# A change to a kernel

A Trainium2 kernel in raw Bass. Each change is traced through the code before it is run; then its result is given, and at the end why.

## The inputs

From the reference program:

~~~python
kernel_name = 'mk_xattn_ffn_d2_seqx_r8_188b6d'
~~~

The reference program's inputs, by name, type and shape:

~~~text
x: float32 [4, 256, 256]
itok_BxS_13_99985: int32 [4, 256]
ctx_2048: float32 [4, 256, 256]
L0_ffn_Wq: float32 [256, 256]
L0_ffn_Wk: float32 [256, 256]
L0_ffn_Wv: float32 [256, 256]
L0_ffn_Wo: float32 [256, 256]
L0_ffn_w_ln1: float32 [256]
L0_ffn_w_ln2: float32 [256]
L0_ffn_Wr: float32 [8, 256]
L0_ffn_Wg: float32 [8, 512, 256]
L0_ffn_Wu: float32 [8, 512, 256]
L0_ffn_Wd: float32 [8, 256, 512]
L1_xattn_w: float32 [256]
L1_xattn_u: float32 [256]
L1_ffn_w1: float32 [1024, 256]
L1_ffn_w2: float32 [256, 1024]
~~~

## The kernel

This version passes the check below. Parts that the changes do not touch are left out, as marked.

~~~python
import concourse.bass as bass
from concourse import mybir
from contextlib import ExitStack
def mixed_block_kernel(nc, x, ids, ctx_t, wqkv_t, wo_t, wr_t, wexp, ln1, ln2, ln2_col, decay, decay_row, bonus, w1_t, w2_t, out):
    F = mybir.dt.float32
    R = mybir.dt.float32r
    BF = mybir.dt.bfloat16
    I32 = mybir.dt.int32
    U32 = mybir.dt.uint32
    ALU = mybir.AluOpType
    ACT = mybir.ActivationFunctionType
    AX = mybir.AxisListType.X
    P = 128
# ... lines 14 to 16 left out
    NT = N // P
    B = 4
    S = N // B
    TB = S // P
    NE_A = ctx_t.shape[1]
    H = 16
    HD = D // H
# ... lines 24 to 35 left out
    with ctx:
        base = ctx.enter_context(ExitStack())
        def sb(scope, name, shape, dt=F):
# ... lines 39 to 115 left out
        xn_b = sb(scope_q, "xn_b", [P, 2, D])
        scope_q.close()
        yc = sb(base, "yc", [P, YB, 2, D])
        hc = sb(base, "hc", [P, 2, D])
# ... lines 120 to 129 left out
        w1_raw = we_hi[:, WE:WE + KC * F1].bitcast(F)
        w2_raw = we_hi[:, WE + KC * F1:WE + KC * F1 + FC * D].bitcast(F)
# ... lines 132 to 150 left out
        v_aug = sb(scope_b, "v_aug", [P, 2, TB, H, 2 * HD])
        junk = sb(scope_b, "junk", [P, 4, 3 * P], BF)
        negmax = sb(scope_b, "negmax", [P, 2, TB, H])
# ... lines 154 to 159 left out
        q_pack = (q_pack0, q_pack2, q_pack1, q_pack0)
        k_pack = (k_pack0, k_pack2, k_pack1, k_pack0)
# ... lines 162 to 204 left out
        bank = [ctx.enter_context(nc.psum_tensor(f"bank{i}", [P, 512], F)) for i in range(8)]
        qk_dram = nc.dram_tensor("qk_dram", (B, 2, 2, P, KC * S), F, kind="Internal").ap()
        xn_dram = nc.dram_tensor("xn_dram", (N, D), F, kind="Internal").ap()
        y_dram = nc.dram_tensor("y_dram", (NSLOT * P, D), F, kind="Internal").ap()
# ... lines 209 to 215 left out
        consts = sem("consts")
# ... lines 217 to 240 left out
        a_u_in = sem("a_u_in")
# ... lines 242 to 245 left out
        a_lo2_in = sem("a_lo2_in")
# ... lines 247 to 250 left out
        a_y_in = sem("a_y_in")
        a_x = sem("a_x")
        b_xn = sem("b_xn")
        b_tr = sem("b_tr")
# ... lines 255 to 259 left out
        pack_in = [sem(f"pack_in{b}") for b in range(B)]
        pack_ones = sem("pack_ones")
        b_v = sem("b_v")
        b_vaug = sem("b_vaug")
        s_done = sem("s_done")
        max_done = sem("max_done")
# ... lines 266 to 312 left out
        c_ev = sem("c_ev")
        c_pq = sem("c_pq")
        c_ytr = sem("c_ytr")
        c_ln = sem("c_ln")
        c_guess = sem("c_guess")
        d_inv_h = sem("d_inv_h")
        d_inv_g = sem("d_inv_g")
        d_deq_h = sem("d_deq_h")
        d_hr = sem("d_hr")
        d_htr = sem("d_htr")
        d_htc = sem("d_htc")
        d_up = sem("d_up")
        d_gelu = sem("d_gelu")
        d_gr = sem("d_gr")
        d_gtr = sem("d_gtr")
        d_gtc = sem("d_gtc")
        d_down = sem("d_down")
        d_out = sem("d_out")
        out_done = [sem(f"out_done{i}") for i in range(2)]
# ... lines 332 to 350 stand in the diff
            b, hp = m // HP, m % HP
            return b - 1 if b >= 1 and hp == at else None
        def quad_at(m):
            g = m // 2 - 1
            return g if m % 2 == 0 and 0 <= g < NP // 2 else None
        KEY_BANK = [4, 5, 7, 3]
        EXP_BANK = [6, 2, 6, 2]
        def values_of(b):
            return ctx_sb[:, :, b * S:(b + 1) * S]
        def wo_turned(m, k):
            return hc[:, m, k * P:(k + 1) * P]
        def keys_of(b):
            return bank[KEY_BANK[b]][:, :].rearrange("p (k t) -> p k t", k=KC)
        @block.sync
        def _(sp):
            xv = x.rearrange("(i p) d -> p i d", p=P)
            sp.dma_start(x_sb[:, 0:2, :], xv[:, 0:2, :]).then_inc(in_x[0], 16)
            sp.dma_start(ctx_sb[:, :, :], ctx_t.rearrange("(k p) e f -> p k (e f)", p=P)).then_inc(in_ctx, 16)
            sp.dma_start(ids_sb[:, :], ids).then_inc(in_small, 16)
            sp.dma_start(x_sb[:, 2:NT, :], xv[:, 2:NT, :]).then_inc(in_x[1], 16)
            for dst, src in ((ln1_sb, ln1), (ln2_row, ln2.to_broadcast([P, D])), (ln2_sb, ln2_col), (decay_sb, decay), (w_row, decay_row), (bonus_sb, bonus)):
                sp.dma_start(dst[:, :], src).then_inc(in_small, 16)
            sp.dma_start(wqkv[:, :, :], wqkv_t.rearrange("(k p) n -> p k n", p=P)).then_inc(in_attn_w, 16)
            sp.dma_start(wo[:, :, :], wo_t.rearrange("(k p) n -> p k n", p=P)).then_inc(in_attn_w, 16)
            sp.dma_start(wr[:, :, :], wr_t.rearrange("(k p) n -> p k n", p=P)).then_inc(in_attn_w, 16)
            sp.dma_start(w1_raw.rearrange("p (k n) -> p k n", k=KC), w1_t.rearrange("k p n -> p k n")).then_inc(in_ffn_w, 16)
            sp.dma_start(w2_raw.rearrange("p (k n) -> p k n", k=FC), w2_t.rearrange("k p n -> p k n")).then_inc(in_ffn_w, 16)
            def load_expert(e):
                r = e % RING
                sp.dma_start(we_lo[:, r * WE:(r + 1) * WE].bitcast(F), wexp[e]).then_inc(in_expert[r], 16)
            for e in range(RING - 1):
                load_expert(e)
            def load_pack(b):
                sp.wait_ge(parts_out[b], 32)
# ... lines 385 to 397 stand in the diff
                    sp.dma_start(qk_dram[b, qk].rearrange("l p (k n) -> p l k n", k=KC),
                                 qk_parts[:, qk, :, :, :].bitcast(F)).then_inc(parts_out[b], 16)
# ... lines 400 to 406 stand in the diff
                sp.dma_start(xn_dram[i * P:(i + 1) * P, :], x2_n[:, i % 2, :]).then_inc(xn_out[i % 2], 16)
            store_parts(0)
            load_pack(0)
            store_parts(1)
            load_pack(1)
            store_parts(2)
            store_max(0)
            load_pack(2)
            store_parts(3)
            store_max(1)
            load_pack(3)
            store_max(2)
            for i in range(TB):
                store_x2(i)
            sp.wait_ge(st_done, 2 * H)
            load_expert(RING - 1)
            store_max(3)
            for i in range(TB, 2 * TB):
                store_x2(i)
            for i in range(2 * TB, NT):
                store_x2(i)
            sp.wait_ge(route_pos, 1)
            for e in range(RING, NE):
                done = sp.value_load(incl_i[0:1, e - RING:e - RING + 1], min_val=0, max_val=NSLOT)
                sp.wait_ge(m_y, done + 1)
                load_expert(e)
            for i in range(NT):
                sp.wait_ge(d_out, i + 1)
                sp.dma_start(out[i * P:(i + 1) * P, :], x_out[:, i % 2, :]).then_inc(out_done[i % 2], 16)
            for u in range(2):
                sp.wait_ge(out_done[u], 16 * (NT // 2))
        @block.gpsimd
        def _(pool):
# ... lines 440 to 451 left out
            g.affine_select(out=ident[:, :], in_=ident[:, :], compare_op=ALU.not_equal, fill=1.0,
                            base=0, pattern=[[-1, P]], channel_multiplier=1).then_inc(consts, 1)
# ... lines 454 to 469 left out
            g.iota(thresh[:, :, :], pattern=[[0, NE], [P, NT]], base=0, channel_multiplier=0,
                   allow_small_or_imprecise_dtypes=True)
            g.iota(iota_s[:, :, :], pattern=[[1, NSE], [0, NE]], base=0, channel_multiplier=0,
                   allow_small_or_imprecise_dtypes=True)
            g.iota(tok_no[:, :], pattern=[[P, NT]], base=0, channel_multiplier=1,
                   allow_small_or_imprecise_dtypes=True)
            link(g.iota(t_row[:, :, :], pattern=[[0, KC], [1, S]], base=0, channel_multiplier=0,
                        allow_small_or_imprecise_dtypes=True))
            g.affine_select(out=t_row[:, :, :], in_=t_row[:, :, :], compare_op=ALU.not_equal, fill=0.0,
                            base=-1, pattern=[[1, KC], [0, S]], channel_multiplier=1)
            g.affine_select(out=ident_b[:, :], in_=ident_b[:, :], compare_op=ALU.not_equal, fill=1.0,
                            base=0, pattern=[[-1, P]], channel_multiplier=1)
            g.affine_select(out=earlier[:, :], in_=earlier[:, :], compare_op=ALU.is_gt, fill=0.0,
                            base=0, pattern=[[1, P]], channel_multiplier=-1)
            for c in (0, 2):
                g.affine_select(out=causal_t[:, c * P:(c + 1) * P], in_=causal_t[:, c * P:(c + 1) * P],
                                compare_op=ALU.is_ge, fill=-BIG, base=0, pattern=[[1, P]], channel_multiplier=-1)
            link(g.affine_select(out=causal[:, P:2 * P], in_=causal[:, P:2 * P], compare_op=ALU.is_ge,
                                 fill=-BIG, base=0, pattern=[[-1, P]], channel_multiplier=1))
# ... lines 489 to 494 stand in the diff
                last = g.tensor_scalar(wqkv[:, k, :], wqkv[:, k, :], ln1_sb[:, k:k + 1], 1.0, ALU.mult, ALU.mult)
            last.then_inc(wqkv_scaled, 1)
            for k in range(KC):
                last = g.tensor_scalar(wr[:, k, :], wr[:, k, :], ln2_sb[:, k:k + 1], 1.0, ALU.mult, ALU.mult)
            last.then_inc(wr_scaled, 1)
            for i in range(NT):
                pool.wait_ge(a_y_in, i + 1)
                link(g.tensor_tensor(x_sb[:, i, :], x_sb[:, i, :], a_y[:, i % 2, 0, :], ALU.add))
                g.tensor_tensor(x_sb[:, i, :], x_sb[:, i, :], a_y[:, i % 2, 1, :], ALU.add).then_inc(a_x, 1)
                pool.wait_ge(stats_in[1], i + 1)
                g.tensor_scalar(rs_tmp[:, 1, i, 0:1], mv[:, 1, i, 1:2], EPS, 1.0, ALU.add, ALU.mult)
                link(g.tensor_scalar(rs_tmp[:, 1, i, 1:2], mv[:, 1, i, 1:2], 1.0 + EPS, EPS * EPS, ALU.mult, ALU.add))
                g.tensor_tensor(rs_b[:, i, :], rs_tmp[:, 1, i, 0:2], neghalf[:, :], ALU.pow).then_inc(rstd_in[1], 1)
# ... lines 508 to 513 stand in the diff
                r = e % RING
                hi = we_hi[:, r * WE:(r + 1) * WE]
                lo = we_lo[:, r * WE:(r + 1) * WE]
                pool.wait_ge(in_expert[r], 16 * (e // RING + 1))
                link(g.tensor_scalar(hi, lo.bitcast(F), 1.0, 0.0, ALU.mult, ALU.add))
                g.tensor_tensor(lo, lo.bitcast(F), hi.bitcast(F), ALU.subtract).then_inc(split_done, 1)
            for m in range(NP + HP):
                bt = ep_batch(m, EP_WO)
                if bt is not None:
                    tiles = slice(bt * TB, (bt + 1) * TB)
                    pool.wait_ge(stats_in[2], TB * (bt + 1))
                    link(g.tensor_scalar(rs_tmp[:, 2, tiles, 1], rs_tmp[:, 2, tiles, 1], EPS, 1.0, ALU.add, ALU.mult))
                    g.tensor_tensor(rs[:, 2, tiles], rs_tmp[:, 2, tiles, 1], neghalf[:, :], ALU.pow).then_inc(rstd_in[2], 1)
            pool.wait_ge(route_tok, 1)
            for u in range(2):
                pool.wait_ge(xn_out[u], 16 * (NT // 2))
            for s in range(NSLOT):
                if s >= GATHERS:
                    pool.wait_ge(xg_in[s % GATHERS], 16 * (s // GATHERS))
                g.indirect_dma_start(xg[:, s, :], None, xn_dram,
# ... lines 534 to 550 left out
            def c_times_v(b):
# ... lines 552 to 554 left out
                if b >= 2:
                    pool.wait_ge(c_ytr, TB * (b - 1))
# ... lines 557 to 589 left out
        def _(act):
# ... lines 591 to 617 left out
            def b_high(m):
# ... lines 619 to 622 left out
                a.activation(qk_parts[:, qk, 0, :, :], bank[7][:, :].rearrange("p (k n) -> p k n", k=KC),
                             ACT.Copy, scale=(HD ** -0.5 if qk == 0 else 1.0)).then_inc(b_hi, 1)
# ... lines 625 to 628 left out
            for i in range(NT):
                act.wait_ge(a_u_in, i + 1)
                a.activation(a_sig[:, i % 2, :], a_u[:, i % 2, :], ACT.Silu).then_inc(a_sig_in, 1)
                if i >= 4:
                    b_high(i - 4)
                act.wait_ge(a_tr2, i + 1)
                if i >= 2:
                    act.wait_ge(a_down, 2 * (i - 1))
                a.activation(a_acthi[:, i % 2, :, :].rearrange("p k n -> p (k n)"), bank[5][:, 0:D],
                             ACT.Copy).then_inc(a_hi2_in, 1)
                if i + 1 < NT:
                    a_share(i + 1)
                if i + 2 < NT:
                    a_first(i + 2)
                a_shares2(i)
                if i >= 2:
                    b_turned(i - 2)
            b_high(4)
            b_high(5)
            def v_copy(b):
                act.wait_ge(b_v, b + 1)
# ... lines 650 to 656 stand in the diff
                act.wait_ge(nm_tr, b + 1)
                if b >= 1:
                    act.wait_ge(nm_in[b - 1], 32)
                a.activation(negmax_t[:, :], bank[EP_Z][0:H, 0:S], ACT.Copy, scale=-1.0).then_inc(nm_row, 1)
            act.wait_ge(wo_tr, 1)
            a.activation(hc[:, :, :].rearrange("p m n -> p (m n)"), bank[4][:, :], ACT.Copy).then_inc(wo_turned_in, 1)
            act.wait_ge(wc_mm, 1)
            a.activation(wc[:, :, :].rearrange("p k e -> p (k e)"), bank[5][:, 0:KC * NE], ACT.Copy).then_inc(wc_in, 1)
            nm_copy(0)
            b_turned(6)
            b_turned(7)
            for m in range(NP + HP):
                b, hp = m // HP, m % HP
                if m < NP:
                    for n in (2 * m, 2 * m + 1):
                        act.wait_ge(st_done, n + 1)
                        if n >= E_RING:
                            act.wait_ge(av_done, n - E_RING + 1)
                        a.activation(E_sb[:, n % E_RING, :], bank[4 + n % 2][:, 0:3 * P], ACT.Exp).then_inc(exp_done, 1)
                if m in NM_AT:
                    nm_copy(NM_AT[m])
                if m in P_AT:
                    b_high(P_AT[m])
                bt = ep_batch(m, EP_HT)
                if bt is not None:
# ... lines 682 to 688 stand in the diff
                gidx = quad_at(m)
                if gidx is not None:
                    act.wait_ge(av_done, 4 * (gidx + 1))
                    if gidx >= 4:
                        act.wait_ge(ep_ot, gidx // 4)
                    a.activation(o_t[:, gidx % 4, :], bank[6][:, 0:S], ACT.Copy).then_inc(o_copied, 1)
            act.wait_ge(gate_d, 1)
            a.activation(gate[:, 1, :], gate[:, 0, :], ACT.Exp).then_inc(gate_e, 1)
            def m_xhigh(s):
                act.wait_ge(m_tr, s + 1)
                if s >= 2:
                    act.wait_ge(m_u, s - 1)
                a.activation(xg_hi[:, s % 2, :, :].rearrange("p k n -> p (k n)"), bank[0][:, 0:D],
                             ACT.Copy).then_inc(m_xhi, 1)
            def m_silu(s):
                act.wait_ge(m_g, s + 1)
                a.activation(sil[:, s % 2, :], bank[1 + s % 2][:, :], ACT.Silu).then_inc(m_sil, 1)
            def m_ahigh(s):
                act.wait_ge(m_at, s + 1)
                a.activation(act_hi[:, s % 2, :, :].rearrange("p k n -> p (k n)"), bank[5][:, :],
# ... lines 709 to 732 left out
            def c_exp(b):
                act.wait_ge(c_tr, TB * (b + 1))
                if b >= 2:
                    act.wait_ge(c_ytr, TB * (b - 1))
# ... lines 737 to 791 left out
        def _(dve):
# ... lines 793 to 798 left out
            def stats(kind, i, src):
                link(v.bn_stats(stat6[:, i % 2, :], src))
                v.bn_aggr(mv[:, kind, i, :], stat6[:, i % 2, :]).then_inc(stats_in[kind], 1)
            def normalise(dst, kind, i, src, factor=None):
                return v.tensor_scalar(dst, src, mv[:, kind, i, 0:1],
# ... lines 804 to 816 left out
            for k in range(KC):
                dve.wait_ge(ctx_hi_in, k + 1)
                v.tensor_tensor(ctx_lo[:, k, :], ctx_sb[:, k, :], ctx_hi[:, k, :].bitcast(F), ALU.subtract)\
# ... lines 820 to 834 left out
            def a_low(i):
                dve.wait_ge(a_hi_in, i + 1)
                v.tensor_tensor(a_lo[:, i % 2, :, :].rearrange("p k n -> p (k n)"), bank[4][:, 0:D],
                                a_hi[:, i % 2, :, :].rearrange("p k n -> p (k n)").bitcast(F), ALU.subtract)\
                    .then_inc(a_lo_in, 1)
            def a_select(i):
# ... lines 841 to 848 left out
                last.then_inc(a_u_in, 1)
# ... lines 850 to 855 left out
            def a_low2(i):
                dve.wait_ge(a_hi2_in, i + 1)
                v.tensor_tensor(a_actlo[:, i % 2, :, :].rearrange("p k n -> p (k n)"), bank[5][:, 0:D],
                                a_acthi[:, i % 2, :, :].rearrange("p k n -> p (k n)").bitcast(F), ALU.subtract)\
                    .then_inc(a_lo2_in, 1)
            def a_others(i):
# ... lines 862 to 867 left out
                last.then_inc(a_y_in, 1)
# ... lines 869 to 877 left out
            def b_low(m):
                qk = m % 2
                dve.wait_ge(b_hi, m + 1)
                v.scalar_tensor_tensor(qk_parts[:, qk, 1, :, :], bank[7][:, :].rearrange("p (k n) -> p k n", k=KC),
                                       HD ** -0.5 if qk == 0 else 1.0, qk_parts[:, qk, 0, :, :].bitcast(F),
                                       ALU.mult, ALU.subtract).then_inc(b_lo, 1)
            def quantise(step):
                j = step // 3
                raw, dst = ((w1_raw, w1q), (w2_raw, w2q))[j]
                if step % 3 == 0:
                    link(v.tensor_scalar(raw, raw, wscale[:, j:j + 1], MAGIC, ALU.mult, ALU.add))
                elif step % 3 == 1:
                    link(v.tensor_scalar(raw, raw, MAGIC + 1.0, MAGIC - 1.0, ALU.min, ALU.max))
                else:
                    last = v.tensor_scalar(dst[:, :, :].rearrange("p k n -> p (k n)"), raw, MAGIC, None, ALU.subtract)
                    if j == 1:
                        last.then_inc(w_quant, 1)
            def row_max(m):
                b, h = where(m)
                dve.wait_ge(s_done, m + 1)
                if h == 0 and b >= 2:
                    dve.wait_ge(nm_tr, b - 1)
                for t in range(TB):
                    keys = (t + 1) * P
                    last = v.tensor_tensor_reduce(
                        out=junk[:, m % 4, t * P:t * P + keys], in0=row_banks(m // 2)[h % 2][:, t * P:t * P + keys],
# ... lines 904 to 909 stand in the diff
                stats(0, i, x_sb[:, i, :])
            a_select(0)
            for i in range(4, NT):
                stats(0, i, x_sb[:, i, :])
            for i in range(NT):
                a_gate(i)
                if i + 2 < NT:
# ... lines 917 to 922 stand in the diff
                if i >= 4:
                    b_low(i - 4)
                if i + 1 < NT:
                    a_select(i + 1)
                if i + 2 < NT:
                    a_low(i + 2)
                if i >= 1:
                    b_stats(i - 1)
                if i == 1:
                    dve.wait_ge(in_ffn_w, 32)
                    v.tensor_reduce(wabs[:, 0:1], w1_raw, AX, ALU.add, apply_absolute_value=True)
                    v.tensor_reduce(wabs[:, 1:2], w2_raw, AX, ALU.add, apply_absolute_value=True).then_inc(w_abs_in, 1)
                if i == 2:
                    dve.wait_ge(w_tot, 1)
                    link(v.tensor_scalar(wmean[:, :], bank[7][:, 0:2], 1.0 / (F1 * D), EPS, ALU.mult, ALU.max))
                    v.reciprocal(wscale[:, :], wmean[:, :]).then_inc(w_scale_in, 1)
                if 0 <= i - QUANT_AT < 3:
                    if i == QUANT_AT:
# ... lines 941 to 964 stand in the diff
                tiles = slice(bt * TB, (bt + 1) * TB)
                v.tensor_tensor(logit[:, tiles, :], bank[EP_Z][:, 0:TB * NE].rearrange("p (t e) -> p t e", t=TB),
                                ratio[:, 1, tiles].unsqueeze(2).to_broadcast([P, TB, NE]), ALU.mult).then_inc(ep_bsc, 1)
            def ep_norm(bt):
                dve.wait_ge(ep_ot, bt + 1)
                for t, src in enumerate((bank[EP_X], bank[EP_Y])):
                    o = src[:, :].rearrange("p (h c) -> p h c", h=H)
                    last = v.reciprocal(rden[:, t, :], o[:, :, HD])
                link(last)
                for t, src in enumerate((bank[EP_X], bank[EP_Y])):
                    o = src[:, :].rearrange("p (h c) -> p h c", h=H)
                    v.tensor_tensor(h_tok[:, t, :].rearrange("p (h d) -> p h d", h=H), o[:, :, 0:HD],
                                    rden[:, t, :].unsqueeze(2).to_broadcast([P, H, HD]), ALU.mult).then_inc(ep_h, 1)
            def ep_add(bt):
                dve.wait_ge(ep_wo, TB * (bt + 1))
                tiles = range(bt * TB, (bt + 1) * TB)
                both = res[:, bt * TB:(bt + 1) * TB, :].rearrange("p t d -> p (t d)")
                link(v.tensor_tensor(both, bank[EP_X][:, :], both, ALU.add))
                for i in tiles:
# ... lines 984 to 991 left out
            def ep_rms(bt):
                dve.wait_ge(rstd_in[2], bt + 1)
                for i in range(bt * TB, (bt + 1) * TB):
# ... lines 995 to 998 left out
            def ep_top(bt):
                dve.wait_ge(ep_lg, bt + 1)
                tiles = range(bt * TB, (bt + 1) * TB)
                both = logit[:, bt * TB:(bt + 1) * TB, :].rearrange("p t e -> p (t e)")
                link(v.tensor_tensor(both, bank[EP_Y][:, 0:TB * NE], both, ALU.add))
                for i in tiles:
                    last = v.max(top8[:, i, :], logit[:, i, :])
                link(last)
                for i in tiles:
                    last = v.max_index(top8i[:, i, :], top8[:, i, :], logit[:, i, :])
                last.then_inc(ep_lgc, 1)
            def split_piece(e, j):
                if j == 0:
                    dve.wait_ge(in_expert[e], 16)
                piece = slice(e * WE + j * WE // W_PIECES, e * WE + (j + 1) * WE // W_PIECES)
                link(v.tensor_copy(we_hi[:, piece], we_lo[:, piece].bitcast(F)))
                low = v.tensor_tensor(we_lo[:, piece], we_lo[:, piece].bitcast(F), we_hi[:, piece].bitcast(F),
                                      ALU.subtract)
                if j == W_PIECES - 1:
                    low.then_inc(split_done, 1)
            for m in range(NP + HP):
                for at, piece in ((EP_BASE, ep_scale), (EP_OT, ep_norm), (EP_WO, ep_top), (EP_WO, ep_add),
                                  (EP_RMS, ep_rms)):
                    bt = ep_batch(m, at)
                    if bt is not None and (bt < B - 1 or at < EP_WO or piece is ep_top):
# ... lines 1024 to 1031 stand in the diff
                for e, at in enumerate(SPLIT_AT):
                    if 0 <= m - at < W_PIECES:
                        split_piece(e, m - at)
            dve.wait_ge(ep_lgc, B)
            for c in range(2):
                last = v.tensor_copy(sel_f[:, c, :], top8i[:, :, c])
            link(last)
            for c in range(2):
                last = v.tensor_tensor(onehot[:, c, :, :], iota_e[:, :, :],
                                       sel_f[:, c, :].unsqueeze(2).to_broadcast([P, NT, NE]), ALU.is_equal)
            link(last)
            v.tensor_tensor(picked[:, 0:NT, :], onehot[:, 0, :, :], onehot[:, 1, :, :], ALU.add).then_inc(picked_in, 1)
            dve.wait_ge(ranks, 1)
            counts = bank[1][:, NT * NE:(NT + 1) * NE]
            link(v.tensor_tensor(cmp_e[:, :, :], thresh[:, :, :], counts.unsqueeze(2).to_broadcast([P, NE, NT]),
                                 ALU.is_lt))
            link(v.tensor_reduce(nslot[:, :], cmp_e[:, :, :], AX, ALU.add))
            link(v.tensor_tensor_scan(incl[:, :], nslot[:, :], zero8[:, :], 0.0, ALU.add, ALU.add))
            link(v.tensor_tensor(rowbase[:, :], incl[:, :], nslot[:, :], ALU.subtract))
            link(v.scalar_tensor_tensor(rank[:, :, :], rowbase[:, :].unsqueeze(1).to_broadcast([P, NT, NE]), float(P),
# ... lines 1052 to 1088 left out
            def m_xlow(s):
                dve.wait_ge(m_xhi, s + 1)
                v.tensor_tensor(xg_lo[:, s % 2, :, :].rearrange("p k n -> p (k n)"), bank[0][:, 0:D],
                                xg_hi[:, s % 2, :, :].rearrange("p k n -> p (k n)").bitcast(F), ALU.subtract)\
                    .then_inc(m_xlo, 1)
            def m_alow(s):
                dve.wait_ge(m_ahi, s + 1)
                v.tensor_tensor(act_lo[:, s % 2, :, :].rearrange("p k n -> p (k n)"), bank[5][:, :],
                                act_hi[:, s % 2, :, :].rearrange("p k n -> p (k n)").bitcast(F), ALU.subtract)\
# ... lines 1098 to 1200 left out
        def _(pe):
            t_ = nc.tensor
            def mm3(dst, l_hi, l_lo, r_hi, r_lo, start, stop):
                t_.matmul(dst, l_hi, r_hi, start=start, stop=False)
                t_.matmul(dst, l_hi, r_lo, start=False, stop=False)
                return t_.matmul(dst, l_lo, r_hi, start=False, stop=stop)
            def transpose_d(dst, src, chunks=KC, idt=None):
                for k in range(chunks):
                    last = t_.transpose(dst[:, k * P:(k + 1) * P], src[:, k * P:(k + 1) * P],
# ... lines 1210 to 1217 left out
            def a_first(i):
                pe.wait_ge(a_h_in, i + 1)
                if i == 0:
                    pe.wait_ge(consts, 1)
# ... lines 1222 to 1224 left out
            def a_upper(i, c):
# ... lines 1226 to 1228 left out
                if i >= 1:
                    pe.wait_ge(a_u_in, i)
# ... lines 1231 to 1236 left out
            def a_lower(i, c):
                pe.wait_ge(a_lo2_in, i + 1)
                if i >= 1:
                    pe.wait_ge(a_y01 if c == 0 else a_y_in, i)
                a_product(i, c, a_acthi, a_actlo, bank[2 + c][:, :]).then_inc(a_down, 1)
            def b_turn(i):
                pe.wait_ge(b_xn, i + 1)
                if i >= 1:
                    pe.wait_ge(b_ht, i)
                transpose_d(bank[6], xn_b[:, i % 2, :]).then_inc(b_tr, 1)
            def b_product(n):
                b, qk = n // 2, n % 2
                if n == 0:
                    pe.wait_ge(wqkv_scaled, 1)
                    pe.wait_ge(w_scale_in, 1)
                else:
                    pe.wait_ge(b_lo, n)
                pe.wait_ge(b_ht, TB * (b + 1))
                for m in range(KC):
                    for k in range(KC):
                        last = t_.matmul(bank[7][:, m * S:(m + 1) * S],
# ... lines 1258 to 1263 stand in the diff
                a_upper(0, c)
            for i in range(NT):
                if i + 1 < NT:
                    a_upper(i + 1, 0)
# ... lines 1268 to 1286 stand in the diff
                        last = t_.matmul(bank[EP_X][:, t * D:(t + 1) * D], h_t[:, k, b * S + t * P:b * S + (t + 1) * P],
                                         wqkv[:, k, 2 * D:3 * D], start=(k == 0), stop=(k == KC - 1))
                last.then_inc(b_v, 1)
            def max_rows(b):
                pe.wait_ge(max_done, H * (b + 1))
                if b == 0:
                    pe.wait_ge(b_lo, 6)
                elif b == 1:
                    pe.wait_ge(b_lo, 2 * B)
                else:
                    pe.wait_ge(ep_htc, b - 1)
# ... lines 1298 to 1322 stand in the diff
                    pe.wait_ge(nm_in[b], 32)
                if r >= 1:
                    pe.wait_ge(exp_done, 2 * r)
# ... lines 1326 to 1332 stand in the diff
                    t_.matmul(bank[4 + odd][:, 0:S], k[parts[odd], j, 0:P], q[parts[odd], j, :], start=False, stop=False)
                for odd in range(2):
                    t_.matmul(bank[4 + odd][:, S:S + P], k[parts[odd], j, P:S], q[parts[odd], j, P:S],
                              start=False, stop=True).then_inc(st_done, 1)
            def weighted_values(g):
                b = 4 * g // H
                pe.wait_ge(exp_done, 4 * g + 4)
                if g % 4 == 0:
                    pe.wait_ge(b_vaug, b + 1)
                if g >= 1:
                    pe.wait_ge(o_copied, g)
                dst = bank[6]
                for half in range(TB):
                    for n in range(4 * g, 4 * g + 4):
                        h = n % H
                        r = slice(32 * (n % 4), 32 * (n % 4) + 32)
                        E = E_sb[:, n % E_RING, :]
                        if half == 0:
                            t_.matmul(dst[r, 0:S], v_aug[:, b % 2, 0, h, :], E[:, 0:S], start=True, stop=False)
                        else:
                            t_.matmul(dst[r, P:S], v_aug[:, b % 2, 1, h, :], E[:, S:S + P], start=False, stop=True)\
                                .then_inc(av_done, 1)
            def ep_turn_o(bt):
                pe.wait_ge(o_copied, 4 * (bt + 1))
                pe.wait_ge(b_vaug, min(bt + 2, B))
                if bt >= 1:
                    pe.wait_ge(stats_in[2], TB * bt)
                    pe.wait_ge(ep_lgc, bt)
                for t in range(TB):
                    for gr in range(H // 4):
                        last = t_.transpose(bank[(EP_X, EP_Y)[t]][:, gr * P:(gr + 1) * P], o_t[:, gr, t * P:(t + 1) * P],
                                            ident[:, :])
                last.then_inc(ep_ot, 1)
            def ep_turn_h(bt):
                pe.wait_ge(ep_h, TB * (bt + 1))
                pe.wait_ge(ep_bsc, bt + 1)
                for t in range(TB):
                    last = transpose_d(bank[EP_Z][:, t * D:(t + 1) * D], h_tok[:, t, :])
                last.then_inc(ep_ht, 1)
            def ep_base(bt):
# ... lines 1373 to 1375 left out
                for t in range(TB):
                    for k in range(KC):
                        last = t_.matmul(bank[EP_Z][:, t * NE:(t + 1) * NE],
# ... lines 1379 to 1381 left out
            def ep_logits(bt):
                pe.wait_ge(ep_htc, bt + 1)
                for t in range(TB):
                    for k in range(KC):
                        last = t_.matmul(bank[EP_Y][:, t * NE:(t + 1) * NE], ho_t[:, t, k, :], wc[:, k, :],
                                         start=(k == 0), stop=(k == KC - 1))
                last.then_inc(ep_lg, 1)
            def ep_out(bt, t):
                for k in range(KC):
                    last = t_.matmul(bank[EP_X][:, t * D:(t + 1) * D], ho_t[:, t, k, :], wo[:, k, :],
                                     start=(k == 0), stop=(k == KC - 1))
                last.then_inc(ep_wo, 1)
            def turn_wo():
                pe.wait_ge(a_lo_in, NT)
                for m in range(KC):
                    for k in range(KC):
                        last = t_.transpose(bank[4][:, (m * KC + k) * P:(m * KC + k + 1) * P],
                                            wo[:, k, m * P:(m + 1) * P], ident[:, :])
                last.then_inc(wo_tr, 1)
            def join_weights():
                pe.wait_ge(wr_scaled, 1)
                pe.wait_ge(wo_turned_in, 1)
                pe.wait_ge(a_lo2_in, NT)
                for k in range(KC):
                    for m in range(KC):
# ... lines 1407 to 1426 stand in the diff
                    score_col_pair(m)
                if m in NM_AT:
                    max_rows(NM_AT[m])
                if m in P_AT:
                    b_product(P_AT[m])
                for at, piece in ((EP_BASE, ep_base), (EP_OT, ep_turn_o), (EP_HT, ep_turn_h), (EP_WO, ep_logits)):
                    bt = ep_batch(m, at)
                    if bt is not None:
                        piece(bt)
                bt = ep_batch(m, EP_WO)
                if bt is not None:
# ... lines 1438 to 1444 stand in the diff
                    pe.wait_ge(b_vaug, b + 1)
# ... lines 1446 to 1453 stand in the diff
            pe.wait_ge(picked_in, 1)
            flat = picked[:, :, :].rearrange("p i e -> p (i e)")
            t_.matmul(bank[1][:, 0:(NT + 1) * NE], earlier[:, :], flat, start=True, stop=False)
            for i in range(NT):
                reps = NT - i
                last = t_.matmul(bank[1][:, (i + 1) * NE:(NT + 1) * NE].rearrange("p (i e) -> p i e", i=reps),
                                 ones_b[:, :], picked[:, i:i + 1, :].to_broadcast([P, reps, NE]),
                                 start=False, stop=(i == NT - 1))
            last.then_inc(ranks, 1)
            ep_out(B - 1, 1)
            for n in range(2 * NT):
                c, i = n // NT, n % NT
                if i == 0:
                    pe.wait_ge(route_oh, c + 1)
                last = t_.matmul(bank[2][:, 0:NSE], slot_oh[:, c, i, :], slot_val[:, c, i, :],
                                 start=(n == 0), stop=(n == 2 * NT - 1))
            last.then_inc(route_mm, 1)
            def m_transpose(s):
                pe.wait_ge(xg_in[s % GATHERS], 16 * (s // GATHERS + 1))
                if s >= 1:
# ... lines 1474 to 1529 left out
            def c_keys(i):
                b, tt = i // TB, i % TB
                dst = keys_of(b)
                if tt == 0:
                    t_.matmul(dst, w_row[:, :], t_row[:, :, :], start=True, stop=False)
                pe.wait_ge(c_h, i + 1)
                for k in range(KC):
                    last = t_.matmul(dst[:, k, tt * P:(tt + 1) * P], hc[:, i % 2, k * P:(k + 1) * P], ident[:, :],
                                     start=False, stop=(tt == TB - 1 and k == KC - 1))
                last.then_inc(c_tr, 1)
            def c_result(i):
                b, tt = i // TB, i % TB
# ... lines 1542 to 1546 left out
                cols = slice(tt * P, (tt + 1) * P)
                for j, (st, now) in enumerate(((q_st, e_now), (p_st, e_v))):
                    for k in range(KC):
                        dst = bank[i % 2][:, (1 - j) * D + k * P:(1 - j) * D + (k + 1) * P]
                        t_.matmul(dst, st[:, b, k, cols], ident[:, :], start=True, stop=False)
                        last = t_.matmul(dst, now[:, b % 2, k, cols], ident[:, :], start=False, stop=True)
# ... lines 1553 to 1558 left out
            def d_up_products(i):
                pe.wait_ge(d_htc, i + 1)
                for c in range(2):
                    if i >= 1:
                        pe.wait_ge(d_gelu, 2 * (i - 1) + c + 1)
                    for k in range(KC):
                        last = t_.matmul(bank[2 + c][:, :], q_ht[:, i % 2, k, :], w1q[:, k, c * 512:(c + 1) * 512],
# ... lines 1566 to 1574 left out
            def d_down_products(i):
# ... lines 1576 to 1578 left out
                elif i == 1:
                    pe.wait_ge(stats_in[4], NT - 1)
                for j in range(FC):
                    last = t_.matmul(bank[7 - i % 2 * 7][:, 0:D], q_gt[:, i % 2, j, :], w2q[:, j, :],
# ... lines 1583 to 1607 left out
def kernel(**inputs):
# ... lines 1609 to 1613 left out
    P, D = 128, 256
# ... lines 1615 to 1623 left out
    odd, dim = np.divmod(odd_dim, hd)
    spread = (2 * (jj * (D // P) + chunk) + odd) * hd + dim
# ... lines 1626 to 1654 left out
~~~

## The check

Each version is built for the chip and then run in the instruction-level simulator with its race detector on. The run must end, and the outputs must be finite and agree with the reference within bounds. A version can fail by a data race, a semaphore race, a deadlock, NaN or inf, wrong values, a read of memory that it has not written, or a refusal by the build. The simulator fills memory that was never written with NaN and refuses most reads of bytes that still belong to an earlier tile.

## Change 1, to the kernel above

~~~diff
--- before.py
+++ after.py
@@ -332,19 +332,23 @@
         block = ctx.enter_context(nc.Block())
         NP = B * H // 2
         HP = H // 2
+        MAX_ROW = 4 * HD - 1
         LEAD = 12
+        FRONT = 10
         NM_AT = {(b + 1) * HP - LEAD + 1: b for b in range(1, B)}
         P_AT = {1: 6, 3: 7}
         QUANT_AT = 2
         W_PIECES = 4
         SPLIT_AT = [2 * HP + 2, 2 * HP + 6, 3 * HP + 2]
         EP_BASE, EP_OT, EP_HT, EP_WO, EP_RMS = 0, 1, 2, 3, 4
-        V_AT = 4
+        V_AT = 5
         EP_X, EP_Y, EP_Z = 0, 1, 7
+        def rows_at(m):
+            return range(FRONT if m == 0 else m + LEAD, min(m + LEAD + 1, NP))
         def row_banks(r):
-            return bank[0:2] if r < LEAD and r % 2 == 0 else bank[2:4]
+            return bank[0:2] if r < LEAD and (r % 2 == 0 or r == 1) else bank[2:4]
         def row_bank_free(r):
-            return 2 * (r - 1) if r < LEAD else 2 * r
+            return 2 * (r - 1) if 3 < r < LEAD else 2 * r
         def where(n):
             return n // H, n % H
         def ep_batch(m, at):
@@ -385,13 +389,13 @@
                 if b == 3:
                     sp.wait_ge(st_done, H)
                 else:
-                    sp.wait_ge(pack_ones, b + 1)
+                    sp.wait_ge(pack_ones, 2 * (b + 1))
                 for qk, pack, order in ((0, q_pack, (0, 1, 0)), (1, k_pack, (0, 0, 1))):
                     for odd in range(2):
                         for c, part in enumerate(order):
-                            r0 = 64 * odd + HD * c
+                            rows = slice(64 * odd + c, 64 * odd + 4 * HD, 4)
                             src = qk_dram[b, qk, part].rearrange("(o d c) (k n) -> o d (c k) n", o=2, d=HD, k=KC)[odd]
-                            sp.dma_start(pack[b][r0:r0 + HD, :, :].bitcast(F), src).then_inc(pack_in[b], 16)
+                            sp.dma_start(pack[b][rows, :, :].bitcast(F), src).then_inc(pack_in[b], 16)
             def store_parts(b):
                 for qk in range(2):
                     sp.wait_ge(b_lo, 2 * b + qk + 1)
@@ -400,7 +404,7 @@
             def store_max(b):
                 sp.wait_ge(nm_row, b + 1)
                 for odd in range(2):
-                    r0 = 64 * odd + 3 * HD
+                    r0 = 64 * odd + MAX_ROW
                     sp.dma_start(q_pack[b][r0:r0 + 1, :, :].bitcast(F), negmax_t[odd:H:2, :].bitcast(F)).then_inc(nm_in[b], 16)
             def store_x2(i):
                 sp.wait_ge(ep_xn, i + 1)
@@ -489,6 +493,7 @@
             pool.sem_inc(consts, 1)
             for b in range(2):
                 g.memset(k_pack[b][:, :, :].bitcast(F), 1.0).then_inc(pack_ones, 1)
+                g.memset(q_pack[b][:, :, :].bitcast(F), 0.0).then_inc(pack_ones, 1)
             pool.wait_ge(in_attn_w, 48)
             pool.wait_ge(in_small, 112)
             for k in range(KC):
@@ -508,6 +513,7 @@
             pool.wait_ge(a_down, 2 * NT)
             pool.wait_ge(stats_in[1], NT)
             g.memset(k_pack[2][:, :, :].bitcast(F), 1.0).then_inc(pack_ones, 1)
+            g.memset(q_pack[2][:, :, :].bitcast(F), 0.0).then_inc(pack_ones, 1)
             for i in range(2):
                 g.memset(v_aug[:, i, :, :, :], 1.0).then_inc(pack_ones, 1)
             def split_expert(e):
@@ -650,7 +656,7 @@
                 if b >= 2:
                     act.wait_ge(av_done, H * (b - 1))
                 if b < 2:
-                    act.wait_ge(pack_ones, 5)
+                    act.wait_ge(pack_ones, 8)
                 a.activation(v_aug[:, b % 2, :, :, 0:HD],
                              bank[EP_X][:, :].rearrange("p (t h d) -> p t h d", t=TB, h=H), ACT.Copy).then_inc(b_vaug, 1)
             def nm_copy(b):
@@ -682,7 +688,7 @@
                     act.wait_ge(ep_ht, bt + 1)
                     a.activation(ho_t[:, :, :, :].rearrange("p t k n -> p (t k n)"), bank[EP_Z][:, :], ACT.Copy)\
                         .then_inc(ep_htc, 1)
-                if m == 0:
+                if m == 1:
                     v_copy(0)
                 if hp == V_AT and b + 1 < B:
                     v_copy(b + 1)
@@ -904,6 +910,9 @@
                         in1=causal[:, 2 * P - keys:2 * P], scale=1.0, scalar=-3e38, op0=ALU.add, op1=ALU.max,
                         accum_out=negmax[:, b % 2, t, h:h + 1])
                 last.then_inc(max_done, 1)
+            def row_pair(r):
+                for n in (2 * r, 2 * r + 1):
+                    row_max(n)
             a_low(0)
             a_low(1)
             for i in range(2, 4):
@@ -917,6 +926,9 @@
                     a_norm(i + 2)
                 if i >= 1:
                     a_others(i - 1)
+                if i == NT - 1:
+                    dve.wait_ge(consts, 2)
+                    row_pair(0)
                 a_low2(i)
                 if i >= 2:
                     b_norm(i - 2)
@@ -941,24 +953,20 @@
                         dve.wait_ge(w_scale_in, 1)
                     for step in range(2 * (i - QUANT_AT), 2 * (i - QUANT_AT) + 2):
                         quantise(step)
-            def row_pair(r):
-                for n in (2 * r, 2 * r + 1):
-                    row_max(n)
+            row_pair(1)
             a_others(7)
-            dve.wait_ge(consts, 2)
-            row_pair(0)
+            row_pair(2)
+            row_pair(3)
             b_low(4)
-            row_pair(1)
             b_stats(7)
-            for r in range(2, 6):
+            for r in range(4, 7):
                 row_pair(r)
             b_low(5)
-            for r in range(6, 8):
-                row_pair(r)
+            row_pair(7)
             b_norm(6)
             row_pair(8)
             b_norm(7)
-            for r in range(9, LEAD):
+            for r in range(9, FRONT):
                 row_pair(r)
             def ep_scale(bt):
                 dve.wait_ge(ep_bs, bt + 1)
@@ -1024,8 +1032,8 @@
                         piece(bt)
                 if m in P_AT:
                     b_low(P_AT[m])
-                if m + LEAD < NP:
-                    row_pair(m + LEAD)
+                for r in rows_at(m):
+                    row_pair(r)
                 if m == 0:
                     link(v.reciprocal(ratio[:, 0, :], rs_b[:, :, 1]))
                     link(v.tensor_tensor(ratio[:, 1, :], ratio[:, 0, :], rs_b[:, :, 0], ALU.mult))
@@ -1258,6 +1266,27 @@
                                          wqkv[:, k, qk * D + m * P:qk * D + (m + 1) * P],
                                          h_t[:, k, b * S:(b + 1) * S], start=(k == 0), stop=(k == KC - 1))
                 last.then_inc(b_qk, 1)
+            def heads_of(r):
+                b, j = r // HP, r % HP
+                return b, j, [slice(64 * odd, 64 * odd + MAX_ROW) for odd in range(2)]
+            def score_row_pair(r):
+                b, j, parts = heads_of(r)
+                if j == 0:
+                    pe.wait_ge(pack_in[b], 192)
+                if r == 0:
+                    pe.wait_ge(a_u_in, NT)
+                elif r == 3:
+                    pe.wait_ge(a_y_in, NT)
+                else:
+                    pe.wait_ge(max_done, row_bank_free(r))
+                q, k = q_pack[b], k_pack[b]
+                for t in range(TB):
+                    for odd in range(2):
+                        last = t_.matmul(row_banks(r)[odd][:, t * P:t * P + (t + 1) * P],
+                                         q[parts[odd], j, t * P:(t + 1) * P], k[parts[odd], j, 0:(t + 1) * P],
+                                         start=True, stop=True)
+                        if t == TB - 1:
+                            last.then_inc(s_done, 1)
             a_first(0)
             a_first(1)
             for c in range(2):
@@ -1268,19 +1297,24 @@
                 a_middle(i)
                 if i + 1 < NT:
                     a_upper(i + 1, 1)
+                if i == NT - 1:
+                    score_row_pair(0)
                 a_lower(i, 0)
                 if i + 2 < NT:
                     a_first(i + 2)
                 if i >= 2:
                     b_turn(i - 2)
+                if i == NT - 1:
+                    score_row_pair(1)
                 a_lower(i, 1)
+                if i == NT - 1:
+                    score_row_pair(2)
                 if i == 2:
                     pe.wait_ge(w_abs_in, 1)
                     pe.wait_ge(consts, 2)
                     t_.matmul(bank[7][:, 0:2], ones_f[:, :], wabs[:, :], start=True, stop=True).then_inc(w_tot, 1)
                 if i >= 3:
                     b_product(i - 3)
-            pe.wait_ge(a_u_in, NT)
             def v_proj(b):
                 for t in range(TB):
                     for k in range(KC):
@@ -1298,25 +1332,6 @@
                 for t in range(TB):
                     last = t_.transpose(bank[EP_Z][0:H, t * P:(t + 1) * P], negmax[:, b % 2, t, :], ident[:, :])
                 last.then_inc(nm_tr, 1)
-            def heads_of(r):
-                b, j = r // HP, r % HP
-                return b, j, [slice(64 * odd, 64 * odd + 3 * HD) for odd in range(2)]
-            def score_row_pair(r):
-                b, j, parts = heads_of(r)
-                if j == 0:
-                    pe.wait_ge(pack_in[b], 192)
-                if r == 1:
-                    pe.wait_ge(a_y_in, NT)
-                elif r >= 2:
-                    pe.wait_ge(max_done, row_bank_free(r))
-                q, k = q_pack[b], k_pack[b]
-                for t in range(TB):
-                    for odd in range(2):
-                        last = t_.matmul(row_banks(r)[odd][:, t * P:t * P + (t + 1) * P],
-                                         q[parts[odd], j, t * P:(t + 1) * P], k[parts[odd], j, 0:(t + 1) * P],
-                                         start=True, stop=True)
-                        if t == TB - 1:
-                            last.then_inc(s_done, 1)
             def score_col_pair(r):
                 b, j, _ = heads_of(r)
                 if j == 0:
@@ -1326,7 +1341,7 @@
                 else:
                     pe.wait_ge(wc_in, 1)
                 q, k = q_pack[b], k_pack[b]
-                parts = [slice(64 * odd, 64 * odd + 3 * HD + 1) for odd in range(2)]
+                parts = [slice(64 * odd, 64 * odd + MAX_ROW + 1) for odd in range(2)]
                 for odd in range(2):
                     t_.matmul(bank[4 + odd][:, 0:3 * P], ident_b[:, :], causal_t[:, :], start=True, stop=False)
                 for odd in range(2):
@@ -1407,20 +1422,19 @@
                         last = t_.matmul(bank[5][:, k * NE:(k + 1) * NE], wo_turned(m, k), wr[:, m, :],
                                          start=(m == 0), stop=(m == KC - 1))
                 last.then_inc(wc_mm, 1)
-            score_row_pair(0)
-            score_row_pair(1)
+            for r in range(3, 6):
+                score_row_pair(r)
             b_product(5)
             turn_wo()
-            for r in range(2, 9):
+            for r in range(6, 9):
                 score_row_pair(r)
-                if r == 4:
+                if r == 7:
                     join_weights()
             max_rows(0)
-            score_row_pair(9)
             b_turn(6)
-            score_row_pair(10)
+            for r in range(9, FRONT):
+                score_row_pair(r)
             b_turn(7)
-            score_row_pair(11)
             for m in range(NP + HP):
                 b, hp = m // HP, m % HP
                 if m < NP:
@@ -1438,7 +1452,7 @@
                     ep_out(bt, 0)
                     if bt < B - 1:
                         ep_out(bt, 1)
-                if m == 0:
+                if m == 1:
                     pe.wait_ge(max_done, 2 * (LEAD - 1))
                     v_proj(0)
                 if hp == V_AT and b + 1 < B:
@@ -1446,8 +1460,8 @@
                     if b >= 1:
                         pe.wait_ge(stats_in[2], TB * b)
                     v_proj(b + 1)
-                if m + LEAD < NP:
-                    score_row_pair(m + LEAD)
+                for r in rows_at(m):
+                    score_row_pair(r)
                 gidx = quad_at(m)
                 if gidx is not None:
                     weighted_values(gidx)
~~~

### Trace

**Step 1. The hunks in order.**
- Constants: `MAX_ROW` = 63, `FRONT` = 10, `V_AT` 4→5, new `rows_at`. `row_banks` changes for row pair r = 1 and `row_bank_free` for r = 1, 2, 3 (banks 0-3, `max_done`).
- SP `load_pack`: threshold `2 * (b + 1)` on `pack_ones`; destination rows become stride 4.
- `store_max`: row 48 of each half becomes row 63.
- Pool: `q_pack[0]`, `q_pack[1]`, `q_pack[2]` get zero memsets, each adding to `pack_ones`.
- ACT: `v_copy` threshold 5→8; `v_copy(0)` moves to m = 1.
- DVE: `row_pair` is defined earlier; `row_pair(0)` runs in trip i = 7; the later pairs are re-ordered; the main loop uses `rows_at`.
- PE: `score_row_pair` is defined earlier; pairs 0, 1, 2 run in trip 7; contraction rows 48→63 and 49→64; the order before the main loop and `v_proj(0)` move.

**Step 2. Pack layout.** `slice(64 * odd + c, 64 * odd + 4 * HD, 4)` with HD = 16 gives 16 rows for each c: c = 0 gives 0,4,…,60 and c = 2 gives 2,6,…,62. The source `[odd]` has 16 d-rows, 8 head slots and S columns, as before, so the shapes match. The stepped partitions are in dim 0 of a DMA; the Trainium skill's page "DMA: Bandwidth & Descriptors" faults partition steps in later dims only. Part c of feature d sits in row 4d+c on both q and k, so the products pair correctly.

Rows 3,7,…,59 carry no part. Are they written? q has 0.0 there and k has 1.0, so each adds 0. Row 63 has k = 1 and q = -max from `store_max`. The row scores use rows 0..62 and exclude it; the column scores use 64 rows and include it. The contributions equal the old ones.

**Step 3. Batch 3 reuses pack 0.** `q_pack = (q_pack0, q_pack2, q_pack1, q_pack0)`, so index 3 relies on the first memset. The batch 3 DMAs touch only c = 0,1,2, so rows 4d+3 for d < 15 stay 0 and k stays 1. Row 63 holds batch 0's value until `store_max(3)`. Batch 3 row scores do not read it, and the column scores wait `nm_in[b]` at 32. `load_pack(3)` waits `st_done` 16, the end of batch 0's column products. No stale value is used.

**Step 4. `pack_ones` counts.** Pool issues k0, q0, k1, q1, then k2, q2, v, v, for totals 2, 4, 6, 8. `load_pack(0..2)` wait 2, 4, 6, so both memsets precede the DMAs. `v_copy` waits 8, both `v_aug` memsets included. One engine makes all increments in order, and each Q7 core finishes its share of one instruction before the next, so a prefix count is sound. `store_max(b)` follows `load_pack(b)` on SP, so its row is also written after the memset.

**Step 5. Banks by hand.**
- r = 0: banks 0,1 after `a_u_in` 8.
- r = 1: banks 0,1, `max_done` 2, so pair 0 is read.
- r = 2: banks 0,1, `max_done` 4, so pair 1 is read.
- r = 3: banks 2,3 after `a_y_in` 8, the release of the `a_lower` outputs.
- r = 4: banks 0,1, last user 2, needs 6; the formula gives 2·3 = 6.
- r = 5: banks 2,3, last user 3, needs 8; given 8.
- r = 11: last user 9, needs 20; given 20.
- r = 12: banks 2,3, last user 11, needs 24; given 24.

`v_proj(0)` writes bank 0 after `max_done` 22, which covers pair 10, the last there. The removed bare `a_u_in` wait survives inside r = 0. No overlap is found.

**Step 6. Does trip i = 7 form a cycle?** PE runs `a_middle(7)`, pair 0, `a_lower(7,0)`, `b_turn(5)`, pair 1, `a_lower(7,1)`, pair 2, `b_product(4)`. DVE runs `a_gate(7)`, `a_others(6)`, row maxima 0, `a_low2(7)`, `b_norm(5)`, `b_low(3)`, `b_stats(6)`, then row maxima 1, `a_others(7)`, 2, 3.

Pair 0 needs `pack_in[0]`, from `b_lo` 2, made by DVE in trip 5 from `b_product(1)` in PE trip 4. DVE's maxima 0 need only pair 0. `a_lower(7,0)` needs `a_lo2_in` 8, after maxima 0. `b_turn(5)` needs `b_norm(5)`, which precedes maxima 1. Pair 1 needs `max_done` 2. Pair 2 needs maxima 1, which come after `b_low(3)` and `b_stats(6)`; neither needs pair 2. The chain always moves forward.

**Step 7. From there to the main loop.** PE: pairs 3,4,5, `b_product(5)`, `turn_wo`, 6, 7, `join_weights`, 8, `max_rows(0)`, `b_turn(6)`, 9, `b_turn(7)`. `b_product(5)` needs `b_lo` 5; `b_low(4)` follows maxima 3 on DVE, and `b_high(4)` needs `b_product(4)` and `parts_out[1]` at 32, from `store_parts(1)` after `b_lo` 4. Pair 8 needs `max_done` 14, pairs 0..6, all before `b_low(5)`. `max_rows(0)` needs 16 and `b_lo` 6: `b_low(5)` and maxima 7 supply them. `b_turn(6)` follows `b_norm(6)`; pair 9 needs 16; `b_turn(7)` follows `b_norm(7)`, after maxima 8, already scored. `s_done` order matches the DVE's pair order throughout.

**Step 8. Main loop trips.** m = 0: `rows_at(0)` = 10, 11, 12, waiting 18, 20, 24; DVE runs 10, 11, 12 in the same trip. m = 1: `b_product(6)`, `v_proj(0)`, then 13. ACT's `v_copy(0)` at m = 1 precedes `weighted_values(0)` at m = 2. Middle, m = 5: pair 17; `max_rows(1)` needs 32, pairs 0..15, done; `v_proj(1)` runs at hp 5. m = 19 takes pair 31; m = 20 gives `range(32, 32)`, empty. `ep_turn_o(0)` at m = 9 needs `b_vaug` 2, made at m = 5. `v_copy(2)` at m = 13 needs `av_done` 16, from group 3 at m = 8. Batch value loads remain ahead of their use.

**Step 9. Shared storage.** `row_pair(0)` now writes `junk` and `negmax` from `scope_b` before `a_low2(7)` and `a_lower(7, …)`. Could these bytes belong to phase A buffers such as `a_acthi`? Likewise, does `q_pack[1]`, now set at the start, share bytes with early buffers? The deciding allocations are left out (lines 39 to 115, 120 to 129, 132 to 150 and 154 to 159). Pool holds the `v_aug` memsets behind `a_down` 16, which hints at reuse near there, but nothing printed places `junk` on a live buffer. `q_pack[2]` sits behind the same waits as `k_pack[2]`. This stays an open risk, not a finding.

**Step 10. Operands and names.** A 63- or 64-row contraction starting at partition 0 or 64 fits the row tiles. Zero memsets through `.bitcast(F)` are legal on Pool in SBUF. `heads_of`, `score_row_pair` and `row_pair` are defined before first use; `dve.wait_ge(consts, 2)` precedes the first read of `causal`.

**Step 11. Weighing.** The printed lines show no wrong count, cycle or bank conflict. The riskiest new access is the early write of `junk` and `negmax` in trip 7, whose placement is unseen; a data race there would be the first failure. For the early PSUM use, `pe.wait_ge(a_u_in, NT)` inside pair 0 and `max_done` 2 and 4 for pairs 1 and 2 close it. The forecast is a pass.

Verdict before the run: it passes the check (chance of passing: 68 in 100).

### Result

The version failed with a data race.

~~~text
RaceCondition: Single-core race (core 0)
WRITE(xn_b) without proper synchronization with prior op READ(hc) which is PE instruction #298, but this WRITE is only synchronized with PE instructions through #297.
Prior Instruction I-3270 :  PE Matmult wait:S[a_lo2_in]>=8 out=[dt.float32@bank5_set:[[512, 128], [1, 8]]] in=[dt.float32@wr_set:[[16, 128], [1, 8]], dt.float32@hc_set:[[512, 128], [1, 128]]] start_tensor_calc=True stop_tensor_calc=False tile_size=(128, 128) tile_position=(0, 0) 
Current Instruction I-1920 : DVE TensorScalarPtr wait:S[b_tr]>=5 out=[dt.float32@xn_b_set:[[512, 128], [1, 256]]] in=[dt.float32@x_sb_set+1536:[[2048, 128], [1, 256]], dt.float32@mv_set+28:[[80, 128], [1, 1]], dt.float32@rs_b_set+13:[[16, 128], [1, 1]]] op0=AluOpType.subtract reverse0=False op1=AluOpType.mult reverse1=False apply_transpose=False is_tensor_scalar_addr=False is_scalar_tensor_tensor=False is_tensor_tensor_scan=False negate_second_output=False  update:S[b_xn]++1
~~~

## Trying a fix

The message sets the DVE write of `xn_b` by `b_norm(6)` (`x_sb_set+1536` is 6 · 256) against a PE read of `hc` in `join_weights`. `hc` is allocated after `scope_q.close()` and shares `xn_b`'s bytes; until `join_weights` ends it holds the turned `wo`. Before the change that call followed pair 4, so the `s_done` wait of `row_pair(7)`, ahead of `b_norm(6)` on DVE, covered it. The change's `if r == 7:` puts it behind pair 7: `s_done` 16 now proves PE only through #297, and #298 is the first joining matmul. `b_tr` 5 is older still. One repair is to finish the join before `b_norm(6)` and `b_norm(7)`. A DVE wait on `wc_mm` would serve; joining after pair 6 restores the order without another wait.

~~~diff
--- before.py
+++ after.py
@@ -1429,5 +1429,5 @@
             for r in range(6, 9):
                 score_row_pair(r)
-                if r == 7:
+                if r == 6:
                     join_weights()
             max_rows(0)
~~~

Pair 7 now follows the join on PE, so `s_done` 16 covers every read of `hc` before either late `xn_b` write. The join's waits need nothing from pair 7: ACT turns `wo` after `b_high(5)`, whose product precedes `turn_wo`, so no cycle appears. No count or bank changes. The remaining risk is a second fault in the main loop, hidden by the early stop, such as storage shared through left-out allocations. Chance of passing: 85 in 100.

The patched version passed the check.

The run confirms that issuing the join before pair 7 removes the reported race and that no later fault shows in the check; the patched version was not run on a chip. One wording of the try is wrong: PE turns `wo` in `turn_wo()`, and ACT only copies the result into `hc`; the order that the try draws from it holds. The lines of `sb` and `b_norm` are left out, so the shared bytes and the late write are read from the message. The patch cures the fault by restoring an order the change had lost, with no added wait. It gives up one pair of the join's postponement. The order still rests on where the join stands; `dve.wait_ge(wc_mm, 1)` before `b_norm(6)`, which no run tested, would state it directly.

## Why change 1 failed

The rule that decides the case is that a wait covers only what was issued up to the increment it counts. MATMULs complete in program order (the Trainium skill's page "TensorE: Matmul & The Clock Gate"), so `s_done` 16 speaks for everything ahead of pair 7's last product and for nothing behind it.

A chip is exposed too: nothing in the failing version's printed order keeps DVE from overwriting `hc` before PE reads it. ACT's copy into `hc` is likely unordered with `b_norm(6)` as well. Whether a chip run would lose the race was not tried.

The trace in hindsight. Step 7 went wrong. It lists "6, 7, `join_weights`, 8" for PE and tests only whether each wait can be met; it does not ask what `join_weights()` reads or who overwrites it next.

Step 9 raised shared storage but tested `junk`, `negmax` and `q_pack`, not the pair that the printed lines offer: `xn_b = sb(scope_q, ...)`, `scope_q.close()`, `hc = sb(base, ...)`, with `wo_turned` returning a slice of `hc`. That is enough to suspect shared bytes. Setting `row_pair(7)` then `b_norm(6)` on DVE beside pair 7 then `join_weights()` on PE would have shown the missing order.

Step 11 repeats the miss and ranks the early `junk` write as riskiest; the patched version keeps that write and passes. The bank and `max_done` counts of step 5 and the order of step 6 hold.

To carry over. When a change moves a block of matmuls past the product whose semaphore another engine waits on, list what that block reads, including buffers allocated after a closed scope, and check that the next writer of those bytes still waits, directly or through another engine, on the increment of the block's last read of them or of a matmul, transpose or drain that PE issues later.
